# A change to a kernel

A Trainium2 kernel in raw Bass. Each change is traced through the code before it is run; then its result is given, and at the end why.

## The inputs

From the reference program:

~~~python
kernel_name = 'mk_xattn_ffn_d2_seqx_r8_ca89b7'
~~~

The reference program's inputs, by name, type and shape:

~~~text
x: float32 [64, 128, 128]
fside_BxSxS_0: float32 [64, 128, 128]
ctx_1024: float32 [64, 120, 128]
L0_xattn_Wq: float32 [128, 128]
L0_xattn_bq: float32 [128]
L0_xattn_Wk: float32 [128, 128]
L0_xattn_bk: float32 [128]
L0_xattn_Wv: float32 [128, 128]
L0_xattn_bv: float32 [128]
L0_xattn_Wp: float32 [128, 128]
L0_xattn_bp: float32 [128]
L0_ffn_wqkv: float32 [24, 128]
L0_ffn_w1: float32 [8, 704, 128]
L0_ffn_w2: float32 [8, 128, 352]
L1_xattn_W_q: float32 [128, 128]
L1_xattn_b_q: float32 [128]
L1_xattn_W_k: float32 [128, 128]
L1_xattn_b_k: float32 [128]
L1_xattn_W_v: float32 [128, 128]
L1_xattn_b_v: float32 [128]
L1_xattn_W_o: float32 [128, 128]
L1_xattn_b_o: float32 [128]
L1_ffn_Wg: float32 [8, 128]
L1_ffn_bg: float32 [8]
L1_ffn_W1: float32 [8, 64, 128]
L1_ffn_W2: float32 [8, 128, 64]
~~~

## The kernel

This version passes the check below. Parts that the changes do not touch are left out, as marked.

~~~python
import concourse.bass as bass
from concourse import mybir
from contextlib import ExitStack, contextmanager
import numpy as np
F32 = mybir.dt.float32
BF16 = mybir.dt.bfloat16
I32 = mybir.dt.int32
ACT = mybir.ActivationFunctionType
ALU = mybir.AluOpType
AX = mybir.AxisListType
B, S, D = 64, 128, 128
H, DH = 16, 8
SC = 120
E = 8
GB = 4
NG = B // GB
# ... lines 17 to 30 left out
    def sem(name):
        held.append(nc.alloc_semaphore(tag + name))
        return held[-1]
# ... lines 34 to 36 left out
class Group:
    def __init__(self, pair, par):
        self.pair, self.par = pair, par
    def __add__(self, k):
        t = self.par + k
        return Group(self.pair + t // 2 if t // 2 else self.pair, t % 2)
    @property
    def n(self):
        return self.pair * 2 + self.par
    @property
    def exists(self):
        return not isinstance(self.pair, int) or 0 <= self.n < NG
def wait(eng, sem, value):
    if isinstance(value, int) and value <= 0:
        return
    eng.wait_ge(sem, value)
def wait_apart(eng, sem, value, passed):
    if isinstance(value, int):
        return wait(eng, sem, value)
    eng.wait_ge(sem, value)
    eng.sem_inc(passed, 1)
# ... lines 58 to 60 left out
def attention_layer(nc, x_in, x_out, side_t_in, ctx_in, ctx_t_in, layer, consts, route, stacks, ys=None, expert_w=None):
    first = layer == 0
# ... lines 63 to 71 left out
    ident, ident_bf, wq, wk, wv, wo, bq, bk, bv_bc, bo_bc, half_neg = consts
    q_scr = nc.dram_tensor(tag + "q_rows", (2, 2, NPART, NPART, DH, H, 2, S), BF16, kind="Internal").ap()
    k_scr = nc.dram_tensor(tag + "k_rows", (2, 2, NPART, DH, H, 2, NK), BF16, kind="Internal").ap()
    NX = 6 if first else 7
# ... lines 76 to 124 left out
    with ExitStack() as c:
        sb = lambda name, shape, dt=F32: c.enter_context(nc.sbuf_tensor(tag + name, shape, dt))
        pb = lambda name, shape, dt=F32: c.enter_context(nc.psum_tensor(tag + name, shape, dt))
        sem = c.enter_context(phase_semaphores(nc, tag))
        two = lambda f: [f(0), f(1)]
        x_t = [sb(f"x{i}", [S, GB, D]) for i in range(NX)]
# ... lines 131 to 133 left out
        mv = sb("mv", [S, GB, 2])
        rstd = sb("rstd", [S, GB])
        xn = sb("xn", [S, GB, D])
# ... lines 137 to 154 left out
        out_t = two(lambda p: sb(f"out{p}", [S, GB, D]))
# ... lines 156 to 160 left out
        x_loaded = two(lambda p: sem(f"x_loaded{p}"))
        src_loaded = [sem(f"src_loaded{i}") for i in range(NS)]
        if first:
            ctx_loaded, ctx_T_loaded = two(lambda p: sem(f"ctx_loaded{p}")), two(lambda p: sem(f"ctx_T_loaded{p}"))
            ctx_cast = sem("ctx_cast")
        stored = two(lambda p: sem(f"stored{p}"))
        if not first:
            routed_added = [two(lambda p: sem(f"routed_added{p}{k}")) for k in range(TOP)]
# ... lines 169 to 172 left out
        aggregated, rstd_ready, normed = sem("aggregated"), sem("rstd_ready"), sem("normed")
        stats_ready, eps_added = sem("stats_ready"), sem("eps_added")
        misc_filled, misc_emptied = sem("misc_filled"), two(lambda p: sem(f"misc_emptied{p}"))
        q_split, k_split, v_ctx_ready = sem("q_split"), sem("k_split"), sem("v_ctx_ready")
        res_ready, split_step = sem("res_ready"), sem("split_step")
        q_cleared, first_split, steps = sem("q_cleared"), sem("first_split"), [0]
        passed = sem("passed")
        stack_filled = two(lambda p: sem(f"stack_filled{p}"))
# ... lines 181 to 194 left out
        def emptied(eng, gj, name, b=0):
            n = job_done(gj, name, b) - 1
            if n >= 0:
                eng.wait_ge(misc_emptied[n % 2], n // 2 + 1)
        if first:
            rt = Router(nc, c, route, sem, out_t, passed, emptied)
# ... lines 201 to 204 left out
        def _(sp):
            def load_x(gl):
                q = gl.par
                emptied(sp, gl + -NX, "OP")
                if not first:
                    wait(sp, routed_added[0][q], gl.pair * 16)
                sp.dma_start(x_t[gl.n % NX][:], x_in[gl.n]).then_inc(x_loaded[q], 16)
# ... lines 212 to 222 left out
            def load_expert_weights():
                sp.wait_ge(max_filled, NG * GB * MT_PER_B)
                sp.wait_ge(sc_filled, NG * UPS * len(CHUNKS))
                sp.dma_start(stacks.w1(), expert_w[0]).then_inc(route.w1_loaded, 16)
                sp.dma_start(stacks.w2(), expert_w[1]).then_inc(route.w2_loaded, 16)
            def zero_spare_rows():
                for k in range(E):
                    sp.dma_start(route.xs[SPARE + k * S:SPARE + (k + 1) * S], route.zeros[:, E + k]).then_inc(route.zeroed, 16)
            def zero_end_rows():
                sp.wait_ge(route.ends_ready, 1)
                for e in range(E):
                    row = sp.value_load(route.end_row[0:1, e:e + 1], min_val=e * REGION, max_val=e * REGION + TOKENS)
                    sp.dma_start(route.xs[bass.ds(row, S)], route.zeros[:, e]).then_inc(route.zeroed, 16)
            def step(g):
# ... lines 237 to 246 left out
                def scratch_free(gs, pr):
                    if gs.exists:
                        wait(sp, st_loaded[gs.par][pr], (gs.pair + 1) * 16 * 2 * NPART)
# ... lines 250 to 268 left out
                def store(gs):
                    emptied(sp, gs, "OP")
                    sp.dma_start(x_out[gs.n], out_t[gs.par][:]).then_inc(stored[gs.par], 16)
# ... lines 272 to 322 left out
            sp.wait_ge(stored[0], NG // 2 * 16)
            sp.wait_ge(stored[1], NG // 2 * 16)
        @block.gpsimd
        def _(pool):
# ... lines 327 to 337 left out
            def fill_rest(p):
                nc.gpsimd.memset(k_st[p][:].rearrange("r t h b s -> r (t h b s)").bitcast(I32), ONE_ONE).then_inc(stack_filled[p], 1)
                pool.wait_ge(stack_filled[p], 1)
            def add_routed(g4, k):
                if not g4.exists:
                    return
                if k == 0:
                    pool.wait_ge(x_loaded[g4.par], (g4.pair + 1) * 16)
                else:
                    pool.wait_ge(routed_added[0][g4.par], (g4.pair + 1) * 16)
                rows = bass.ts(g4.n * TOP + k, S * GB)
                pool.dma_start(x_t[g4.n % NX][:], ys[rows].rearrange("(s b) d -> s b d", b=GB),
                               accum_op=ALU.add).then_inc(routed_added[k][g4.par], 16)
            def step(g):
# ... lines 352 to 357 stand in the diff
                        pool.wait_ge(ctx_cast, g2.n + 1)
                        split([kf[:], ctx_T[g2.par][:]], k_parts, k_split, (g2.n - 1) * 4)
                    if g3.exists:
                        wait_apart(pool, aggregated, g3.n + 1, passed)
                        nc.gpsimd.tensor_scalar(rstd[:], mv[:, :, 1], EPS, None, ALU.add).then_inc(eps_added, 1)
                        wait_apart(pool, eps_added, g3.n + 1, passed)
                        nc.gpsimd.tensor_tensor(rstd[:], rstd[:], half_neg[:], ALU.pow).then_inc(rstd_ready, 1)
                    if g1.exists:
                        wait_apart(pool, pv_done, (g1.n - 1) * UPS, passed)
                        wait_apart(pool, ctx_loaded[g1.par], (g1.pair + 1) * 16, passed)
                        nc.gpsimd.tensor_copy(
                            v_t[1][g1.par][:, :, :, 0:DH],
                            ctx_t[g1.par][:].rearrange("s b (h d) -> s b h d", d=DH)).then_inc(v_ctx_ready, 1)
                    if later:
# ... lines 372 to 393 stand in the diff
                        for b in range(GB):
# ... lines 395 to 405 stand in the diff
                        nc.gpsimd.tensor_scalar(rstd[:], mv[:, :, 1], EPS, None, ALU.add).then_inc(eps_added, 1)
                        wait(pool, eps_added, g3.n + 1)
                        nc.gpsimd.tensor_tensor(rstd[:], rstd[:], half_neg[:], ALU.pow).then_inc(rstd_ready, 1)
                    if g3.n == 0:
                        deviation()
                    if later:
                        emptied(pool, g2, "QP")
# ... lines 413 to 418 left out
                        split([kf[:]], k_parts, k_split, (g3.n - 1) * 4)
                    if g3.exists and g3.n > 0:
                        deviation()
                    add_routed(g + 4, 1)
                    if g.exists:
                        pool.wait_ge(normed, g.n + 1)
                        r = x_t[g.n % NX]
# ... lines 426 to 433 stand in the diff
            if first:
                rt.scattering_done(pool)
        @block.scalar
        def _(act):
            def evac(g, k, job):
                _, _, name, b = job
                gj = g + job_group(*job)
                act.wait_ge(misc_filled, job_no(g, k) + 1)
                misc, bank_emptied = misc_banks[job_no(g, k) % 2], misc_emptied[job_no(g, k) % 2]
                n0 = KEYS[0]
                by_batch = lambda n: misc[:, 0:GB * n].rearrange("r (b s) -> r b s", b=GB)
# ... lines 445 to 455 left out
                elif name == "MT":
                    pr = b // 2
                    if (gj + -1).exists:
                        act.wait_ge(shift_loaded[(gj + -1).par][pr], ((gj + -1).pair + 1) * 32)
# ... lines 460 to 472 left out
            def cast_context(g2):
                act.wait_ge(ctx_T_loaded[g2.par], (g2.pair + 1) * 16)
# ... lines 475 to 511 left out
        def _(dve):
# ... lines 513 to 516 left out
            def clear_rest(p):
                nc.vector.memset(q_st[p][:].rearrange("r t h b s -> r (t h b s)").bitcast(I32), 0).then_inc(q_cleared, 1)
            def set_ones(p):
                nc.vector.memset(k_st[p][:].rearrange("r t h b s -> r (t h b s)").bitcast(I32), ONE_ONE).then_inc(stack_filled[p], 1)
# ... lines 521 to 526 left out
            def evac(g, k, job):
# ... lines 528 to 530 left out
                misc, bank_emptied = misc_banks[job_no(g, k) % 2], misc_emptied[job_no(g, k) % 2]
                if name == "XT":
                    nc.vector.tensor_copy(xnT[:], misc[:]).then_inc(bank_emptied, 1)
                elif name == "VP":
                    n = KEYS[0]
                    wait(dve, pv_done, (gj.n - 1) * UPS)
                    nc.vector.tensor_tensor(
# ... lines 538 to 540 left out
                        ALU.add).then_inc(bank_emptied, 1)
                elif name == "OB":
# ... lines 543 to 547 left out
                    nc.vector.tensor_tensor(att[:, b], o_v[:, :, 0:DH], rden[:].unsqueeze(2).to_broadcast([S, H, DH]),
                                            ALU.mult).then_inc(bank_emptied, 1)
                elif name == "AT":
                    nc.vector.tensor_copy(attT[:], misc[:]).then_inc(bank_emptied, 1)
                elif name == "OP":
                    dve.wait_ge(res_ready, gj.n + 1)
                    wait(dve, stored[gj.par], gj.pair * 16)
                    nc.vector.tensor_tensor(out_t[gj.par][:].rearrange("s b d -> s (b d)"), misc[:],
                                            x_t[gj.n % NX][:].rearrange("s b d -> s (b d)"), ALU.add).then_inc(bank_emptied, 1)
            def statistics(g3, part):
                if part == 0:
                    if first:
                        dve.wait_ge(x_loaded[g3.par], (g3.pair + 1) * 16)
                    else:
                        dve.wait_ge(routed_added[1][g3.par], (g3.pair + 1) * 16)
                    wait(dve, aggregated, g3.n)
                if part < 2:
                    for b in range(2 * part, 2 * part + 2):
                        nc.vector.bn_stats(stats[:, b], x_t[g3.n % NX][:, b]).then_inc(stats_ready, 1)
                else:
                    wait_apart(dve, stats_ready, (g3.n + 1) * GB, passed)
                    if first:
                        wait(dve, normed, g3.n)
                    for b in range(GB):
                        last = nc.vector.bn_aggr(mv[:, b], stats[:, b])
                    last.then_inc(aggregated, 1)
            def normalise(g3, part):
                if part == 0:
                    dve.wait_ge(rstd_ready, g3.n + 1)
                    wait(dve, misc_filled, job_done(g3 + -1, "XT"))
                for b in range(2 * part, 2 * part + 2):
                    last = nc.vector.tensor_scalar(xn[:, b], x_t[g3.n % NX][:, b], mv[:, b, 0:1], rstd[:, b:b + 1],
                                                   ALU.subtract, ALU.mult)
                if part == 1:
                    last.then_inc(normed, 1)
            if first:
                INPUT_STAGES = {
                    (0, 3): (statistics, 0), (1, 0): (statistics, 1), (1, 1): (statistics, 2),}
            else:
                INPUT_STAGES = {(2, 0): (statistics, 0), (2, 1): (statistics, 1), (3, 0): (statistics, 2),
# ... lines 588 to 613 left out
            def split_first_group(g0):
                if first:
                    emptied(dve, g0, "KP")
                    dve.wait_ge(ctx_cast, 1)
                    split_first([kf[:], ctx_T[0][:]], k_parts, k_split)
                emptied(dve, g0, "QP")
                dve.wait_ge(k_split, 1)
                split_first([qf[:]], q_parts, q_split)
            def split_first_keys(g0):
                emptied(dve, g0, "KP")
                split_first([kf[:]], k_parts, k_split)
            def between(g, u, k):
                if (u, k) in INPUT_STAGES and (g + 3).exists:
                    stage, part = INPUT_STAGES[u, k]
                    stage(g + 3, part)
                if first and (u, k) in ROUTE_STAGES:
# ... lines 630 to 635 stand in the diff
                    clear_rest(1)
                    set_ones(1)
                if not first and g.n == -3:
                    split_first_keys(g + 3)
                if not first and g.n == -2:
                    split_first_group(g + 2)
                for u in range(UPS):
                    for what, i in UNIT:
                        if what == "job":
                            for k, j in jobs_at(g, u, i, ON_DVE):
                                evac(g, k, j)
                        elif what == "max":
                            if g1.exists:
                                row_maxima(g1, u // 2, (u % 2) * MT_PER_U + i)
                            between(g, u, i)
# ... lines 651 to 658 stand in the diff
            if first:
                rt.tile_table(dve)
        @block.tensor
        def _(pe):
            mm = nc.tensor.matmul
            def fill(g, k, job):
                _, _, name, b = job
                gj = g + job_group(*job)
                n = job_no(g, k)
                misc = misc_banks[n % 2]
                wait(pe, misc_emptied[n % 2], n // 2)
                if name in ("RX", "RQ", "RC"):
                    rt.fill(pe, gj, name, misc).then_inc(misc_filled, 1)
                    return
                if name == "XT":
                    pe.wait_ge(normed, gj.n + 1)
# ... lines 675 to 703 left out
            def scores(g, u, i):
# ... lines 705 to 707 left out
                if i == 0 and hf == 0 and b % 2 == 0:
                    pe.wait_ge(shift_loaded[p][b // 2], (g.pair + 1) * 32)
# ... lines 710 to 716 left out
            def max_tile(g, b, k):
                p = g.par
                i = mx_no(g, b, k)
                if k == 0 and b % 2 == 0:
                    pe.wait_ge(st_loaded[p][b // 2], (g.pair + 1) * 16 * 2 * NPART)
# ... lines 722 to 766 left out
def constants(nc, c, w_attn, b_attn, b_rows, wqkv_t, route):
    sb = lambda name, shape, dt=F32: c.enter_context(nc.sbuf_tensor("C_" + name, shape, dt))
    ident, ident_bf, half_neg = sb("ident", [128, 128]), sb("ident_bf", [128, 128], BF16), sb("half_neg", [S, GB])
    w, bias, bias_bc = sb("w", [D, 8, D]), sb("bias", [D, 4]), sb("bias_bc", [S, 4, D])
    route.ident, route.half_neg = ident, half_neg
    route.before, route.ones, route.wT = sb("before", [128, 128], BF16), sb("ones", [128, 128], BF16), sb("wT", [D, 3 * E])
    with ExitStack() as p:
        sem = p.enter_context(phase_semaphores(nc, "C_"))
# ... lines 775 to 777 left out
        def _(sp):
            sp.dma_start(bias[:], b_attn).then_inc(bias_loaded, 16)
            sp.dma_start(w[:], w_attn).then_inc(route.consts_loaded, 16)
            sp.dma_start(bias_bc[:], b_rows.unsqueeze(0).to_broadcast([S, 4, D])).then_inc(route.consts_loaded, 16)
            sp.dma_start(route.wT[:], wqkv_t).then_inc(route.consts_loaded, 16)
        @block.gpsimd
        def _(pool):
# ... lines 785 to 802 left out
            done(nc.gpsimd.iota(route.zeros[:, :, D + 1].bitcast(I32), pattern=[[S, 2 * E]], base=TOKENS * TOP,
                                channel_multiplier=1))
        @block.vector
        def _(dve):
            dve.wait_ge(made, 1)
            nc.vector.tensor_copy(ident_bf[:], ident[:])
            dve.wait_ge(bias_loaded, 16)
            for layer in range(2):
                nc.vector.tensor_scalar(bias[:, 2 * layer:2 * layer + 1], bias[:, 2 * layer:2 * layer + 1], float(DH) ** -0.5, None, ALU.mult)
    return [(ident, ident_bf, *(w[:, 4 * layer + i] for i in range(4)), bias[:, 2 * layer:2 * layer + 1],
             bias[:, 2 * layer + 1:2 * layer + 2], bias_bc[:, 2 * layer], bias_bc[:, 2 * layer + 1], half_neg) for layer in range(2)]
TOKENS = B * S
F = 352
# ... lines 816 to 821 stand in the diff
ROUTED_ROWS = SPARE + E * S
FC = (F + 127) // 128
FP = FC * 128
def loop_groups(eng, step):
    for n in range(-3, 2):
        step(Group(n // 2, n % 2))
    with eng.Fori(1, NG // 2 - 2) as pair:
        step(Group(pair, 0))
        step(Group(pair, 1))
    for n in range(NG - 4, NG + 2):
        step(Group(n // 2, n % 2))
class Router:
    def __init__(self, nc, c, route, sem, out_t, passed, emptied):
        self.nc, self.route = nc, route
        self.out_t, self.passed, self.emptied = out_t, passed, emptied
# ... lines 837 to 843 stand in the diff
        self.max, self.sum, self.weighted, self.logits = (sb(n, [S, GB, E]) for n in ("max", "sum", "weighted", "logits"))
        self.top, self.top_i = sb("top", [S, GB, 8]), sb("top_i", [S, GB, 8], mybir.dt.uint32)
        self.idx_f, self.gap, self.e2 = sb("idx_f", [S, GB, TOP]), sb("gap", [S, GB]), sb("e2", [S, GB])
        self.den, self.g0 = sb("den", [S, GB]), sb("g0", [S, GB])
        self.picked, self.picked_pos = sb("picked", [S, GB, TOP, E]), sb("picked_pos", [S, GB, TOP, E])
# ... lines 849 to 860 stand in the diff
        ins.then_inc(self.order, 1)
    def after(self, dve, g, result):
        wait_apart(dve, self.order, g.n * len(self.CHAIN) + self.CHAIN.index(result) + 1, self.passed)
    def statistics(self, dve, g, part):
        if part == 0:
            self.emptied(dve, g, "OP")
            wait(dve, self.aggregated, g.n)
        if part < 2:
            for b in range(2 * part, 2 * part + 2):
# ... lines 870 to 886 stand in the diff
            q, k = self.qkv[:, :, 0:E], self.qkv[:, :, E:2 * E]
            self.emptied(dve, g, "RQ")
            self.made(v.tensor_tensor(self.products[:], q.unsqueeze(3).to_broadcast(full),
                                      k.unsqueeze(2).to_broadcast(full), ALU.mult))
        elif part == 1:
            self.after(dve, g, "products")
            self.made(v.tensor_reduce(self.max[:], self.products[:], AX.X, ALU.max))
        else:
            self.after(dve, g, "max")
            v.tensor_tensor(self.products[:], self.products[:], self.max[:].unsqueeze(3).to_broadcast(full),
                            ALU.subtract).then_inc(self.shifted, 1)
    def weigh(self, dve, g, part):
        v, full = self.nc.vector, [S, GB, E, E]
        if part == 0:
            wait_apart(dve, self.exp_ready, g.n + 1, self.passed)
# ... lines 902 to 904 left out
    def form_logits(self, dve, g, part):
# ... lines 906 to 918 left out
    def pick(self, dve, g, part):
        v, picks = self.nc.vector, [S, GB, TOP, E]
        if part == 0:
            self.after(dve, g, "top")
            v.tensor_tensor(self.gap[:], self.top[:, :, 1], self.top[:, :, 0], ALU.subtract).then_inc(self.gap_ready, 1)
# ... lines 924 to 932 left out
        else:
            self.after(dve, g, "picked")
            v.tensor_tensor(self.hits[:], self.picked[:, :, 0], self.picked[:, :, 1], ALU.add).then_inc(self.hits_ready, 1)
    def form_slots(self, dve, g, part):
        v, picks = self.nc.vector, [S, GB, TOP, E]
        if part == 0:
            wait_apart(dve, self.e2_ready, g.n + 1, self.passed)
            v.tensor_scalar(self.den[:], self.e2[:], 1.0, None, ALU.add)
            self.emptied(dve, g, "RC")
            self.made(v.tensor_tensor(self.pos[:], self.ranks[:, 0:GB],
                                      self.route.count[:].unsqueeze(1).to_broadcast([S, GB, E]), ALU.add))
        elif part == 1:
            self.after(dve, g, "pos")
            v.tensor_tensor(self.route.count[:], self.route.count[:], self.ranks[:, GB], ALU.add)
            v.reciprocal(self.g0[:], self.den[:])
            self.made(v.tensor_tensor(self.picked_pos[:], self.picked[:], self.pos[:].unsqueeze(2).to_broadcast(picks), ALU.mult))
        elif part == 2:
            self.after(dve, g, "picked_pos")
# ... lines 951 to 961 stand in the diff
        def link(ins):
            links[0] += 1
            ins.then_inc(r.table_order, 1)
            dve.wait_ge(r.table_order, links[0])
        dve.wait_ge(self.order, NG * len(self.CHAIN))
        v.tensor_copy(r.end_row[:], r.count[0:1]).then_inc(r.ends_ready, 1)
        link(v.tensor_tensor(r.nf[:], r.count[:], r.region0[:], ALU.subtract))
        link(v.tensor_scalar(r.ni[:], r.nf[:], float(S - 1), None, ALU.add))
# ... lines 970 to 972 left out
        for e in range(1, E):
            link(v.tensor_tensor(r.te[:, e:e + 1], r.te[:, e - 1:e], r.ntf[:, e:e + 1], ALU.add))
# ... lines 975 to 983 left out
    def take(self, act, g, name, misc):
        if name == "RX":
            return self.nc.scalar.copy(self.xnT[:], misc[:])
        if name == "RQ":
            return self.nc.scalar.copy(self.qkv[:].rearrange("s b e -> s (b e)"), misc[:, 0:GB * 3 * E])
        return self.nc.scalar.copy(self.ranks[:].rearrange("s b e -> s (b e)"), misc[:, 0:(GB + 1) * E])
    def exponents(self, act, g):
        act.wait_ge(self.shifted, g.n + 1)
        self.nc.scalar.activation(self.exps[:], self.products[:], ACT.Exp).then_inc(self.exp_ready, 1)
    def gap_exponent(self, act, g):
        act.wait_ge(self.gap_ready, g.n + 1)
        self.nc.scalar.activation(self.e2[:], self.gap[:], ACT.Exp).then_inc(self.e2_ready, 1)
    def fill(self, pe, g, name, misc):
        mm = self.nc.tensor.matmul
# ... lines 998 to 1004 stand in the diff
                last = mm(misc[:, b * 3 * E:(b + 1) * 3 * E], self.xnT[:, b * S:(b + 1) * S], self.route.wT[:],
                          start=True, stop=True)
        else:
            pe.wait_ge(self.hits_ready, g.n + 1)
            hits = self.hits[:].rearrange("s b e -> s (b e)")
            for b in range(GB + 1):
                for earlier in range(b):
                    last = mm(misc[:, b * E:(b + 1) * E], self.route.ones[:], hits[:, earlier * E:(earlier + 1) * E],
                              start=(earlier == 0), stop=(b == GB and earlier == b - 1))
                if b < GB:
                    last = mm(misc[:, b * E:(b + 1) * E], self.route.before[:], hits[:, b * E:(b + 1) * E],
# ... lines 1016 to 1040 stand in the diff
    (6, 3): (1, Router.form_products, 0), (7, 1): (1, Router.form_products, 1), (7, 3): (1, Router.form_products, 2),
}
class Stacks:
    def __init__(self, nc, c):
        two = lambda name, columns: [c.enter_context(nc.sbuf_tensor(f"{name}{p}", [128, columns], BF16)) for p in range(2)]
        self.q, self.k = two("stack_q", 4 * H * S), two("stack_k", 4 * H * (S + SC))
    def of_queries(self, p):
# ... lines 1048 to 1056 left out
        sb = lambda name, shape, dt=F32: c.enter_context(nc.sbuf_tensor("route_" + name, shape, dt))
        sem = c.enter_context(phase_semaphores(nc, "route_"))
        self.consts_loaded, self.w1_loaded, self.w2_loaded = sem("consts_loaded"), sem("w1_loaded"), sem("w2_loaded")
        self.zeroed, self.ends_ready, self.table_order = sem("zeroed"), sem("ends_ready"), sem("table_order")
        self.xs = xs
        self.count, self.region0 = sb("count", [S, E]), sb("region0", [S, E])
        self.iota_e, self.iota_ei = sb("iota_e", [S, E]), sb("iota_ei", [S, E], I32)
        self.row_i = sb("row_i", [S, TOP, GB], I32)
# ... lines 1065 to 1071 left out
def expert_tiles(nc, ys, route, stacks):
    xs, tile_row, tile_expert = route.xs, route.tile_row, route.tile_expert
    with ExitStack() as c:
        sb = lambda name, shape, dt=F32: c.enter_context(nc.sbuf_tensor("M_" + name, shape, dt))
        pb = lambda name, shape, dt=F32: c.enter_context(nc.psum_tensor("M_" + name, shape, dt))
        sem = c.enter_context(phase_semaphores(nc, "M_"))
        two = lambda f: [f(0), f(1)]
        ident = route.ident
        W1, W2 = 2 * FP, FC * D
        w1_all, w2_all = stacks.w1(), stacks.w2()
        NX, NY, NW, PIECES = 6, 4, 3, 16
        w1 = [sb(f"w1_{i}", [D, W1]) for i in range(NW)]
        w2 = [sb(f"w2_{i}", [128, W2]) for i in range(NW)]
        x_t = [sb(f"x{i}", [S, ROW]) for i in range(NX)]
# ... lines 1086 to 1091 left out
        x_loaded = [sem(f"x_loaded{i}") for i in range(NX)]
# ... lines 1093 to 1106 left out
        def _(sp):
            sp.wait_ge(route.zeroed, 2 * E * 16)
            def step(t):
                tl = t + 3
                if has(tl):
                    if has(tl - NX):
                        sp.wait_ge(y_stored[(tl - NX) % NY], ((tl - NX) // NY + 1) * 16)
                    r = row_of(sp, tl)
                    sp.dma_start(x_t[tl % NX][:], xs[bass.ds(r, S)]).then_inc(x_loaded[tl % NX], 16)
            run(step)
        @block.gpsimd
        def _(pool):
            pool.wait_ge(route.w2_loaded, 16)
            def step(t):
                tw, ts = t + 2, t - 1
                if has(tw):
                    e_w = expert_of(pool, tw)
                    wait(pool, y_done, tw - NW + 1)
                    nc.gpsimd.tensor_copy(w2[tw % NW][:], w2_all[:, bass.ds(e_w * W2, W2)]).then_inc(w2_ready, 1)
                if has(ts):
                    pool.wait_ge(y_ready, ts + 1)
                    token_row = x_t[ts % NX][:, D + 1:D + 2].bitcast(mybir.dt.uint32)
                    nc.gpsimd.indirect_dma_start(
                        out=ys, out_offset=bass.IndirectOffsetOnAxis(ap=token_row, axis=0),
                        in_=y_t[ts % NY][:], in_offset=None).then_inc(y_stored[ts % NY], 16)
# ... lines 1132 to 1135 left out
        def _(pe):
            def step(t):
                tx, th, ty = t + 2, t + 1, t
                if has(tx):
                    p = tx % 2
                    pe.wait_ge(x_loaded[tx % NX], (tx // NX + 1) * 16)
                    wait(pe, xT_ready, tx - 1)
                    nc.tensor.transpose(ps_x[p][:, 0:S], x_t[tx % NX][:, 0:D], ident[:]).then_inc(x_turned, 1)
# ... lines 1144 to 1164 left out
        def _(act):
            act.wait_ge(route.w1_loaded, 16)
            def step(t):
                tw, th = t + 3, t + 1
                if has(tw):
                    e_w = expert_of(act, tw)
                    wait(act, g_done, tw - NW + 1)
                    nc.scalar.copy(w1[tw % NW][:], w1_all[:, bass.ds(e_w * W1, W1)]).then_inc(w1_ready, 1)
# ... lines 1173 to 1179 left out
        def _(dve):
# ... lines 1181 to 1186 left out
            def step(t):
# ... lines 1188 to 1193 left out
                if has(th):
# ... lines 1195 to 1198 left out
                    nc.vector.tensor_tensor(hT[p][:], act_a[p][:], ps_g[p][:, 0:FC * S], ALU.mult).then_inc(hT_ready, 1)
                if 0 <= t - PIECES < PIECES:
                    prepare_stacks(t - PIECES)
                if has(ty):
# ... lines 1203 to 1205 left out
                    nc.vector.tensor_scalar(y_t[ty % NY][:], ps_y[p][:, 0:D], x_t[ty % NX][:, D:D + 1], None,
                                            ALU.mult).then_inc(y_ready, 1)
            run(step)
R = 64
ER = E * R
SCALING = 2.0
def adapter_layer(nc, x_v, o_v, wg_t, bg, W1_t, W2_t):
    with ExitStack() as c:
        sb = lambda name, shape, dt=F32: c.enter_context(nc.sbuf_tensor("F_" + name, shape, dt))
        pb = lambda name, shape, dt=F32: c.enter_context(nc.psum_tensor("F_" + name, shape, dt))
        sem = c.enter_context(phase_semaphores(nc, "F_"))
        two = lambda f: [f(0), f(1)]
        ident, half_neg, euler = sb("ident", [128, 128]), sb("half_neg", [S, GB]), sb("euler", [S, GB])
# ... lines 1219 to 1221 left out
        x_t = two(lambda p: sb(f"x{p}", [S, GB, D]))
        res_t = two(lambda p: sb(f"res{p}", [S, GB, D]))
        stats, mv, rstd, xn = sb("stats", [S, GB, 6]), sb("mv", [S, GB, 2]), sb("rstd", [S, GB]), sb("xn", [S, GB, D])
# ... lines 1225 to 1227 left out
        diff, e2, den, gates = sb("diff", [S, GB]), sb("e2", [S, GB]), sb("den", [S, GB]), sb("gates", [S, GB, TOP])
# ... lines 1229 to 1232 left out
        out_t = two(lambda p: sb(f"out{p}", [S, GB, D]))
# ... lines 1234 to 1236 left out
        passed, order = sem("passed"), sem("order")
        x_loaded, res_loaded, stored = (two(lambda p: sem(f"{n}{p}")) for n in ("x_loaded", "res_loaded", "stored"))
# ... lines 1239 to 1248 left out
        def _(sp):
            def load_weights():
                sp.dma_start(wgT[:], wg_t).then_inc(loaded, 16)
                sp.dma_start(bg_bc[:], bg.unsqueeze(0).to_broadcast([S, E])).then_inc(loaded, 16)
                sp.dma_start(w1T[:], W1_t).then_inc(loaded, 16)
                sp.dma_start(w2T[:], W2_t).then_inc(loaded, 16)
            def step(g):
                g3, gm = g + 3, g + -1
                if g3.exists:
                    wait_apart(sp, normed, g3.n - 1, passed)
                    sp.dma_start(x_t[g3.par][:], x_v[g3.n]).then_inc(x_loaded[g3.par], 16)
# ... lines 1260 to 1264 left out
                if gm.exists:
                    wait_apart(sp, summed, (gm.n + 1) * GB, passed)
                    sp.dma_start(o_v[gm.n], out_t[gm.par][:]).then_inc(stored[gm.par], 16)
            loop_groups(sp, step)
            for p in range(2):
                sp.wait_ge(stored[p], NG // 2 * 16)
        @block.gpsimd
        def _(pool):
            nc.gpsimd.memset(half_neg[:], -0.5).then_inc(cleared, 1)
            pool.wait_ge(cleared, 1)
            nc.gpsimd.memset(ident[:], 0.0).then_inc(cleared, 1)
# ... lines 1276 to 1281 left out
            nc.gpsimd.memset(euler[:], float(np.e)).then_inc(cleared, 1)
            pool.wait_ge(cleared, 4)
            def step(g):
                g1, g2 = g + 1, g + 2
                if g2.exists:
                    wait_apart(pool, aggregated, g2.n + 1, passed)
                    nc.gpsimd.tensor_scalar(rstd[:], mv[:, :, 1], EPS, None, ALU.add).then_inc(eps_added, 1)
                    wait_apart(pool, eps_added, g2.n + 1, passed)
                    nc.gpsimd.tensor_tensor(rstd[:], rstd[:], half_neg[:], ALU.pow).then_inc(rstd_ready, 1)
                if g1.exists:
                    wait_apart(pool, gap_ready, g1.n + 1, passed)
                    nc.gpsimd.tensor_tensor(e2[:], euler[:], diff[:], ALU.pow).then_inc(e2_ready, 1)
            loop_groups(pool, step)
        @block.tensor
        def _(pe):
            pe.wait_ge(made, 1)
            def step(g):
                g1 = g + 1
                for b in range(GB):
                    if b == 0 and g1.exists:
                        pe.wait_ge(normed, g1.n + 1)
# ... lines 1303 to 1306 left out
                    if b == 1 and g1.exists:
# ... lines 1308 to 1310 left out
                        wait(pe, gap_ready, g1.n)
# ... lines 1312 to 1357 left out
        def _(dve):
            v_ = nc.vector
            dve.wait_ge(made, 2)
            def step(g):
                g1, g2 = g + 1, g + 2
                links = [0]
                def link(ins):
                    links[0] += 1
                    ins.then_inc(order, 1)
                    wait_apart(dve, order, g1.n * ORDER + links[0], passed)
# ... lines 1368 to 1421 left out
def encoder(nc, a, out):
    x1, x3 = (nc.dram_tensor(n, (NG, S, GB, D), F32, kind="Internal").ap() for n in ("x1", "x3"))
    xs = nc.dram_tensor("routed_in", (ROUTED_ROWS, ROW), F32, kind="Internal").ap()
    ys = nc.dram_tensor("routed_out", (TOKENS * TOP + 2 * E * S, D), F32, kind="Internal").ap()
    with ExitStack() as c:
        route, stacks = Route(nc, c, xs), Stacks(nc, c)
# ... lines 1428 to 1469 left out
~~~

## The check

Each version is built for the chip and then run in the instruction-level simulator with its race detector on. The run must end, and the outputs must be finite and agree with the reference within bounds. A version can fail by a data race, a semaphore race, a deadlock, NaN or inf, wrong values, a read of memory that it has not written, or a refusal by the build. The simulator fills memory that was never written with NaN and refuses most reads of bytes that still belong to an earlier tile.

## Change 1, to the kernel above

~~~diff
--- before.py
+++ after.py
@@ -352,6 +352,8 @@
                 g1, g2, g3 = g + 1, g + 2, g + 3
                 later = g2.exists and g2.n > 0
                 if first:
+                    if (g + -4).exists:
+                        rt.scatter(pool, g + -4, 1)
                     if later:
                         wait_apart(pool, q_split, g2.n, passed)
                         emptied(pool, g2, "KP")
@@ -372,22 +374,12 @@
                         emptied(pool, g2, "QP")
                         wait_apart(pool, k_split, g2.n + (1 if KP_FIRST else 0), passed)
                         split([qf[:]], q_parts, q_split, (g2.n - 1) * 4 + (2 if KP_FIRST else 0))
-                    late = g.n < NG
+                    if (g + -1).exists:
+                        rt.deviation(pool, g + -1)
+                        if g.n < NG:
+                            rt.normalise(pool, nc.gpsimd, g + -1, 0)
                     if g.n <= NG and (g + -3).exists:
                         rt.scatter(pool, g + -3, 0)
-                    if g.n == NG:
-                        rt.scatter(pool, g + -3, 1)
-                    if g.exists:
-                        pool.wait_ge(normed, g.n + 1)
-                        r = x_t[g.n % NX]
-                        nc.gpsimd.tensor_tensor(r[:], r[:], bo_bc[:].unsqueeze(1).to_broadcast([S, GB, D]),
-                                                ALU.add).then_inc(res_ready, 1)
-                    if (g + -1).exists:
-                        rt.deviation(pool, g + -1)
-                    if (g + -1).exists and late:
-                        rt.normalise(pool, nc.gpsimd, g + -1, 0)
-                    if late and (g + -3).exists:
-                        rt.scatter(pool, g + -3, 1)
                     if g3.exists:
                         pool.wait_ge(rstd_ready, g3.n + 1)
                         wait(pool, misc_filled, job_done(g2, "XT"))
@@ -395,11 +387,17 @@
                             last = nc.gpsimd.tensor_scalar(xn[:, b], x_t[g3.n % NX][:, b], mv[:, b, 0:1], rstd[:, b:b + 1],
                                                            ALU.subtract, ALU.mult)
                         last.then_inc(normed, 1)
-                    if (g + -2).exists and g.n >= NG:
+                    if g.exists:
+                        pool.wait_ge(normed, g.n + 1)
+                        r = x_t[g.n % NX]
+                        nc.gpsimd.tensor_tensor(r[:], r[:], bo_bc[:].unsqueeze(1).to_broadcast([S, GB, D]),
+                                                ALU.add).then_inc(res_ready, 1)
+                    if g.n == NG:
+                        rt.scatter(pool, g + -2, 0)
+                    if g.n == NG + 1:
+                        rt.scatter(pool, g + -3, 1)
                         for k in range(TOP):
                             rt.scatter(pool, g + -2, k)
-                    if (g + -1).exists and late:
-                        rt.normalise(pool, nc.gpsimd, g + -1, 1)
                 else:
                     def deviation():
                         wait(pool, aggregated, g3.n + 1)
@@ -426,8 +424,8 @@
                         nc.gpsimd.tensor_tensor(r[:], r[:], bo_bc[:].unsqueeze(1).to_broadcast([S, GB, D]),
                                                 ALU.add).then_inc(res_ready, 1)
             if first:
-                for p in range(2):
-                    nc.gpsimd.memset(rt.xn[p][:, :, :, D:ROW], 0.0)
+                for rows in rt.xn:
+                    nc.gpsimd.memset(rows[:, :, D:ROW], 0.0)
                 fill_rest(0)
                 pool.wait_ge(route.consts_loaded, 48)
             run_steps(pool, step, LAST_STEP)
@@ -630,6 +628,10 @@
                     behind, stage, part = ROUTE_STAGES[u, k]
                     if (g + -behind).exists:
                         stage(rt, dve, g + -behind, part)
+                if first and (g.n, u, k) == (NG + 1, 2, 1):
+                    rt.regate(dve, g + -3, 0)
+                if first and (g.n, u, k) == (NG + 1, 5, 3):
+                    rt.normalise(dve, nc.vector, g + -2, 1)
             def step(g):
                 g1 = g + 1
                 if first and g.n == -1:
@@ -651,8 +653,7 @@
                     if u % 4 == 3 and g1.exists:
                         shift_parts(g1, u // 4)
                     if first and (g.n, u) == (NG, 4):
-                        for k in range(TOP):
-                            rt.normalise(dve, nc.vector, g + -1, k)
+                        rt.normalise(dve, nc.vector, g + -1, 0)
                 if first and g.n == -2:
                     split_first_group(g + 2)
             run_steps(dve, step, LAST_STEP)
@@ -816,6 +817,8 @@
 TOP = 2
 REGION = TOKENS + S
 ROW = D + 4
+RING = 3
+GATE_COLUMNS = 2
 TILES = TOKENS * TOP // S + E - 1
 TILE_COLUMNS = (TILES + S - 1) // S
 SPARE = E * REGION
@@ -837,7 +840,8 @@
         sb = lambda name, shape, dt=F32: c.enter_context(nc.sbuf_tensor("R_" + name, shape, dt))
         two = lambda f: [f(0), f(1)]
         self.stats, self.mv, self.rstd = sb("stats", [S, GB, 6]), sb("mv", [S, GB, 2]), sb("rstd", [S, GB])
-        self.xn = two(lambda p: sb(f"xn{p}", [S, TOP, GB, ROW]))
+        self.xn = [sb(f"xn{i}", [S, GB, ROW]) for i in range(RING)]
+        self.second = two(lambda p: sb(f"second{p}", [S, GB, 2]))
         self.xnT, self.qkv = sb("xnT", [D, GB * S]), sb("qkv", [S, GB, 3 * E])
         self.products = sb("products", [S, GB, E, E])
         self.exps = sb("exps", [S, GB, E, E])
@@ -849,12 +853,17 @@
         self.hits = sb("hits", [S, GB, E], BF16)
         self.ranks, self.pos = sb("ranks", [S, GB + 1, E]), sb("pos", [S, GB, E])
         self.slot_f = sb("slot_f", [S, GB, TOP])
-        self.slot = two(lambda p: sb(f"slot{p}", [S, GB, TOP], mybir.dt.uint32))
+        self.slot = [sb(f"slot{i}", [S, GB, TOP], mybir.dt.uint32) for i in range(RING)]
         (self.stats_ready, self.aggregated, self.eps_added, self.rstd_ready, self.normed, self.shifted, self.exp_ready,
-         self.gap_ready, self.e2_ready, self.hits_ready, self.slot_ready, self.order, self.copied) = (sem("R_" + n) for n in (
-             "stats_ready", "aggregated", "eps_added", "rstd_ready", "normed", "shifted", "exp_ready", "gap_ready",
-             "e2_ready", "hits_ready", "slot_ready", "order", "copied"))
-        self.scattered = two(lambda p: two(lambda k: sem(f"R_scattered{p}{k}")))
+         self.gap_ready, self.e2_ready, self.hits_ready, self.slot_ready, self.order, self.copied, self.regated) = (
+             sem("R_" + n) for n in (
+                 "stats_ready", "aggregated", "eps_added", "rstd_ready", "normed", "shifted", "exp_ready", "gap_ready",
+                 "e2_ready", "hits_ready", "slot_ready", "order", "copied", "regated"))
+        self.scattered = [two(lambda k: sem(f"R_scattered{i}{k}")) for i in range(RING)]
+    def rows(self, g, k):
+        return (g.n + 1) % RING if k and g.n == NG - 1 else g.n % RING
+    def scatters_of(self, i, k, before):
+        return sum(self.rows(Group(n // 2, n % 2), k) == i for n in range(before)) * GB * 16
     CHAIN = ("products", "max", "weighted", "reciprocals", "logits", "top", "top_index", "index", "picked",
              "pos", "picked_pos", "slots")
     def made(self, ins):
@@ -870,17 +879,25 @@
                 self.nc.vector.bn_stats(self.stats[:, b], self.out_t[g.par][:, b]).then_inc(self.stats_ready, 1)
         else:
             wait_apart(dve, self.stats_ready, (g.n + 1) * GB, self.passed)
-            wait(dve, self.copied, g.n)
+            wait(dve, self.normed, g.n)
             for b in range(GB):
                 last = self.nc.vector.bn_aggr(self.mv[:, b], self.stats[:, b])
             last.then_inc(self.aggregated, 1)
     def normalise(self, eng, vec, g, k):
         eng.wait_ge(self.rstd_ready, g.n + 1)
-        wait(eng, self.scattered[g.par][k], g.pair * GB * 16)
+        i = self.rows(g, k)
+        wait(eng, self.scattered[i][1], self.scatters_of(i, 1, g.n))
         for b in range(GB):
-            last = vec.tensor_scalar(self.xn[g.par][:, k, b, 0:D], self.out_t[g.par][:, b], self.mv[:, b, 0:1],
+            last = vec.tensor_scalar(self.xn[i][:, b, 0:D], self.out_t[g.par][:, b], self.mv[:, b, 0:1],
                                      self.rstd[:, b:b + 1], ALU.subtract, ALU.mult)
+        if k:
+            eng.wait_ge(self.slot_ready, g.n + 1)
+            last = vec.tensor_copy(self.xn[i][:, :, D:D + GATE_COLUMNS], self.second[g.par][:])
         last.then_inc(self.copied if k else self.normed, 1)
+    def regate(self, dve, g, part):
+        i = self.rows(g, 0)
+        dve.wait_ge(self.scattered[i][0], self.scatters_of(i, 0, g.n + 1))
+        self.nc.vector.tensor_copy(self.xn[i][:, :, D:D + GATE_COLUMNS], self.second[g.par][:]).then_inc(self.regated, 1)
     def form_products(self, dve, g, part):
         v, full = self.nc.vector, [S, GB, E, E]
         if part == 0:
@@ -951,11 +968,13 @@
             self.made(v.tensor_reduce(self.slot_f[:], self.picked_pos[:], AX.X, ALU.add))
         else:
             self.after(dve, g, "slots")
-            v.tensor_copy(self.xn[g.par][:, 0, :, D], self.g0[:])
-            v.tensor_tensor(self.xn[g.par][:, 1, :, D], self.e2[:], self.g0[:], ALU.mult)
-            v.tensor_scalar(self.xn[g.par][:, :, :, D + 1].bitcast(I32), self.route.row_i[:], float(g.n * TOP * GB * S),
-                            None, ALU.add)
-            v.tensor_copy(self.slot[g.par][:], self.slot_f[:]).then_inc(self.slot_ready, 1)
+            second = self.second[g.par][:]
+            first = self.xn[self.rows(g, 0)][:, :, D:D + GATE_COLUMNS]
+            v.tensor_copy(first[:, :, 0], self.g0[:])
+            v.tensor_tensor(second[:, :, 0], self.e2[:], self.g0[:], ALU.mult)
+            for k, columns in enumerate((first, second)):
+                v.tensor_scalar(columns[:, :, 1].bitcast(I32), self.route.row_i[:, k], float(g.n * TOP * GB * S), None, ALU.add)
+            v.tensor_copy(self.slot[g.n % RING][:], self.slot_f[:]).then_inc(self.slot_ready, 1)
     def tile_table(self, dve):
         v, r = self.nc.vector, self.route
         links = [0]
@@ -998,7 +1017,7 @@
         if name == "RX":
             pe.wait_ge(self.normed, g.n + 1)
             for b in range(GB):
-                last = self.nc.tensor.transpose(misc[:, b * S:(b + 1) * S], self.xn[g.par][:, 0, b, 0:D], self.route.ident[:])
+                last = self.nc.tensor.transpose(misc[:, b * S:(b + 1) * S], self.xn[self.rows(g, 0)][:, b, 0:D], self.route.ident[:])
         elif name == "RQ":
             self.emptied(pe, g, "RX")
             for b in range(GB):
@@ -1016,25 +1035,30 @@
                               start=(b == 0), stop=True)
         return last
     def deviation(self, pool, g):
-        wait(pool, self.copied, g.n)
+        wait(pool, self.normed, g.n)
         wait_apart(pool, self.aggregated, g.n + 1, self.passed)
         self.nc.gpsimd.tensor_scalar(self.rstd[:], self.mv[:, :, 1], EPS, None, ALU.add).then_inc(self.eps_added, 1)
         wait_apart(pool, self.eps_added, g.n + 1, self.passed)
         self.nc.gpsimd.tensor_tensor(self.rstd[:], self.rstd[:], self.route.half_neg[:], ALU.pow).then_inc(self.rstd_ready, 1)
     def scatter(self, pool, g, k):
         pool.wait_ge(self.slot_ready, g.n + 1)
-        pool.wait_ge(self.copied, g.n + 1)
+        pool.wait_ge(self.normed, g.n + 1)
+        if k and g.n == NG - 1:
+            pool.wait_ge(self.copied, 1)
+        elif k:
+            pool.wait_ge(self.regated, g.n + 1)
+        i = self.rows(g, k)
         for b in range(GB):
             self.nc.gpsimd.indirect_dma_start(
-                out=self.route.xs, out_offset=bass.IndirectOffsetOnAxis(ap=self.slot[g.par][:, b, k:k + 1], axis=0),
-                in_=self.xn[g.par][:, k, b], in_offset=None).then_inc(self.scattered[g.par][k], 16)
+                out=self.route.xs, out_offset=bass.IndirectOffsetOnAxis(ap=self.slot[g.n % RING][:, b, k:k + 1], axis=0),
+                in_=self.xn[i][:, b], in_offset=None).then_inc(self.scattered[i][k], 16)
     def scattering_done(self, pool):
-        for p in range(2):
+        for i in range(RING):
             for k in range(TOP):
-                pool.wait_ge(self.scattered[p][k], NG // 2 * GB * 16)
+                pool.wait_ge(self.scattered[i][k], self.scatters_of(i, k, NG))
 ROUTE_STAGES = {
     (0, 1): (2, Router.weigh, 0), (0, 3): (2, Router.weigh, 1), (1, 0): (2, Router.form_logits, 0),
-    (1, 2): (2, Router.form_logits, 1), (2, 0): (2, Router.form_logits, 2), (2, 2): (2, Router.pick, 0),
+    (1, 1): (4, Router.regate, 0), (1, 2): (2, Router.form_logits, 1), (2, 0): (2, Router.form_logits, 2), (2, 2): (2, Router.pick, 0),
     (2, 3): (2, Router.pick, 1), (3, 0): (2, Router.pick, 2), (3, 1): (1, Router.statistics, 0),
     (3, 2): (1, Router.statistics, 1), (3, 3): (1, Router.statistics, 2), (4, 0): (2, Router.form_slots, 0),
     (4, 2): (2, Router.form_slots, 1), (5, 0): (2, Router.form_slots, 2), (5, 1): (2, Router.form_slots, 3),
~~~

### Trace

1. The diff, hunk by hunk.
 - Pool `step`: `rt.scatter(g-4, 1)` becomes the first item. `rt.deviation` and `rt.normalise(..., 0)` move ahead of `scatter(g-3, 0)`. The residual add moves after attention's `normed`. The tail gets new scatters at g.n == NG and NG+1.
 - Pool preamble: columns D:ROW of each `rt.xn` buffer are zeroed.
 - DVE `between`: `regate` of group g-3 at (NG+1,2,1), and `normalise(...,1)` of group g-2 at (NG+1,5,3). The u == 4 hook keeps only k = 0.
 - Constants RING = 3 and GATE_COLUMNS = 2.
 - Router: `xn` becomes three [S,GB,ROW] buffers, with new `second` (two) and three `slot` buffers, `regated`, six `scattered` semaphores, `rows` and `scatters_of`.
 - Router `statistics` and `deviation` wait on `normed`, not `copied`. `normalise` takes ring waits, and `regate` is new.
 - `form_slots`, the RX fill, `scatter`, `scattering_done` and `ROUTE_STAGES` follow the new layout.

2. Can `g.n % RING` index a Python list? This layer already uses `x_t[g.n % NX]` on a list, so g.n is an int here. NG = 64/4 = 16. The ring uses 3·4·132·4 = 6336 bytes per partition against 2·2·4·132·4 = 8448 before. `second` adds 64 and `slot` 32, so space shrinks. Three more semaphores are needed in total; the full count is not printed.

3. Pool tail, by step.
 - Step 15: scatter(11,1), then (12,0).
 - Step 16: (12,1), (13,0) by `g.n <= NG`, then (14,0).
 - Step 17: (13,1) at the top, then (14,1), (15,0), (15,1).
 - Each group goes once per k, provided step 17 is the last. `LAST_STEP` is not printed; the old code also sent group 15 at step 17, which needs that step.

4. Ring reuse, middle trip. Group 5 uses buffer 2: normalise at step 6, gates at step 7 (5,1), scatter k=0 at step 8, regate at step 9 (1,1), scatter k=1 at step 9. Group 8 normalises into buffer 2 at pool step 9. It waits `scattered[2][1]` >= `scatters_of(2,1,8)`; groups 2 and 5 give 2·64 = 128, exactly all issued. Scatter(5,1) waited `regated` >= 6, and regate(5) waited `scattered[2][0]` >= 128, so that one wait covers the k=0 DMAs too. The matmul read of the buffer (RX) precedes `slot_ready`, which both scatters wait for.

5. Does the gate write of group 8 in DVE `form_slots` race with the DMA of scatter(5,1)? Pool normalise(8) waits for that DMA and increments `normed`. The RX fill waits `normed`, and DVE `form_products` waits `emptied(..., "RQ")` behind it. The write is ordered after the DMA. The same path orders it after the preamble memset on the first trips, and orders the rewriting of `slot[2]`.

6. `second` has only two buffers. Group 5's is written at step 7 (5,1) and read by regate at step 9 (1,1). Group 7 overwrites the same parity at step 9 (5,1), after that read, which DVE's own waits on `order` in between cover. The read-after-write is covered: regate waits for scatter(5,0), which waited `slot_ready` >= 6. At the end, regate(13) reads `second[1]` at (1,1), form_slots(15) rewrites it at (5,1), and normalise(15,1) reads it at (5,3) after `eng.wait_ge(self.slot_ready, g.n + 1)`.

7. Group 15. `rows(15,0)` = 0 and `rows(15,1)` = 16 % 3 = 1. normalise(15,0) on DVE at step 16 waits `scattered[0][1]` >= 320 (groups 0,3,6,9,12); scatter(12,1) opens pool step 16. normalise(15,1) waits `scattered[1][1]` >= 320 (1,4,7,10,13); scatter(13,1) opens pool step 17. Scatter(15,1) waits `copied` >= 1, the single increment. Final totals: scattered[0][0] 384, [0][1] 320, [1][0] 320, [1][1] 384, [2][*] 320. `scattering_done` computes the same values from `rows`.

8. `regated`: groups 0..13 by `ROUTE_STAGES` at (1,1), group 14 at (17,2,1), so 15 in all. Scatter(14,1) waits for 15. regate(14) waits `scattered[2][0]` >= 320, and scatter(14,0) was issued in pool step 16.

9. Could pool's new first wait close a cycle? At step g pool waits for DVE (1,1) of step g. That DVE point waits for scatter(g-4,0), from pool step g-1. Before it, DVE needs attention's `normed` >= g+3, also from pool step g-1. The row maxima of g+1 need splits of pool step g-1. Does a KP evacuation before (1,1) need this step's split? `split_first_group(g + 2)` at step -2 shows that KP and QP of g+2 belong to step g, so their reuse of `kf` and `qf` depends on the splits of g+1, one pool step earlier. The job table itself is not printed.

10. Pool step g-1 before its scatter waits for `aggregated` of group g-2, from DVE step g-1 (3,3), and for scatter(g-5,1) at its own top. Both are earlier than DVE (1,1) of step g. In step 17 pool waits for DVE (1,1), (2,1), (5,1), (5,3) in that order, and DVE waits only for scatters already issued. No cycle appears.

11. The residual add now follows `rt.deviation`, which waits for DVE (3,3) of the same step. Does OP need `res_ready` of group g before that? Router `statistics` at (3,1) handles g-1 after its OP, and the u == 4 hook at step 16 handles group 15, so OP of g-1 runs in step g. Its residual came from pool step g-1. That closes.

12. `mv` and `rstd` lost their `copied` guard. Apart from Router `deviation` itself, their only reader for groups 0..14 is now the k=0 normalise, and both writers wait `normed` >= g.n. Group 15's second read has no later writer. `out_t[g.par]` is overwritten by OP(n+2); DVE has by then waited Router `normed` >= n+1 in `statistics` of n+1. Router `normed` is incremented by pool 15 times and by DVE once; DVE first waits `rstd_ready` >= 16, behind pool's `normed` >= 15 wait.

13. Semaphores shared by four DMAs: the Trainium skill on DMA warns that partial counts from a later DMA can satisfy a wait. Here every wait is for the full total issued so far, and the next scatter on that semaphore sits behind `regated`, or behind a normalise that follows the wait. It closes.

14. Values. `regate` copies gate and row index together as fp32; the index is an int32 bit pattern, a subnormal float. Could it be flushed? The Trainium skill describes stream conversion to fp32 but states no flush for a same-dtype copy, so some risk stays. The integers are small, so none is a NaN pattern. `row_i[:, k]` is [S,GB], matching `columns[:, :, 1]`. Columns D+2 and D+3 keep their zeros. Operands are SBUF on DVE, starting at partition 0, with legal dtypes.

15. Weighing: no definite fault is found. The riskiest new access is regate's overwrite of the gate columns under the k=0 scatter, closed by `dve.wait_ge(self.scattered[i][0], self.scatters_of(i, 0, g.n + 1))`. Residual doubt lies in the subnormal copy and the unprinted job table. The forecast is a pass.

Verdict before the run: it passes the check (chance of passing: 82 in 100).

### Result

The version passed the check. It also gave the right result on a Trainium2 chip.

## Why change 1 passed

A near version failed with a data race:

~~~text
RaceCondition: Single-core race (core 0)
WRITE(R_slot0) without proper synchronization with prior op READ(R_slot0) that updates L0_R_scattered01 to 16, but this WRITE only waited on L0_R_scattered01 >= 0.
Prior Instruction I-1098 :  PL DMACopy out=[dt.float32@routed_in_set:[[132, 67584], [1, 132]]] in=[dt.float32@R_xn0_set:[[528, 128], [1, 132]], dt.uint32@R_slot0_set+1:[[8, 128], [1, 1]], R[Pool_last_index_1096]] queue=qPoolDynamic mode=Copy oob_is_err=True cce_op=AluOpType.bypass single_packet=False ant_dge_precooked=False  update:S[L0_R_scattered01]+=16
[cut]
~~~

From that version to this one (the hunks that bear on the fault; 4 others are left out):

~~~diff
--- before.py
+++ after.py
@@ -853,5 +854,5 @@
         self.ranks, self.pos = sb("ranks", [S, GB + 1, E]), sb("pos", [S, GB, E])
         self.slot_f = sb("slot_f", [S, GB, TOP])
-        self.slot = two(lambda p: sb(f"slot{p}", [S, GB, TOP], mybir.dt.uint32))
+        self.slot = [sb(f"slot{i}", [S, GB, TOP], mybir.dt.uint32) for i in range(RING)]
         (self.stats_ready, self.aggregated, self.eps_added, self.rstd_ready, self.normed, self.shifted, self.exp_ready,
          self.gap_ready, self.e2_ready, self.hits_ready, self.slot_ready, self.order, self.copied, self.regated) = (
@@ -971,5 +975,5 @@
             for k, columns in enumerate((first, second)):
                 v.tensor_scalar(columns[:, :, 1].bitcast(I32), self.route.row_i[:, k], float(g.n * TOP * GB * S), None, ALU.add)
-            v.tensor_copy(self.slot[g.par][:], self.slot_f[:]).then_inc(self.slot_ready, 1)
+            v.tensor_copy(self.slot[g.n % RING][:], self.slot_f[:]).then_inc(self.slot_ready, 1)
     def tile_table(self, dve):
         v, r = self.nc.vector, self.route
@@ -1047,5 +1051,5 @@
         for b in range(GB):
             self.nc.gpsimd.indirect_dma_start(
-                out=self.route.xs, out_offset=bass.IndirectOffsetOnAxis(ap=self.slot[g.par][:, b, k:k + 1], axis=0),
+                out=self.route.xs, out_offset=bass.IndirectOffsetOnAxis(ap=self.slot[g.n % RING][:, b, k:k + 1], axis=0),
                 in_=self.xn[i][:, b], in_offset=None).then_inc(self.scattered[i][k], 16)
     def scattering_done(self, pool):
~~~

The rule comes from the message: a write by DVE needs a wait that covers the earlier DMA read. For groups 0 to 13 the k = 1 scatter of group n is delayed to pool step n+4.

In the near version, `self.slot[g.par]` makes group 2 rewrite slot0 in `form_slots` at DVE step 4, (5,1). Scatter(0,1), issued in pool step 4, reads the same buffer. DVE's `regate` waits only for `scattered[0][0]`. Group 2's `normalise` waits for `scattered[2][1]` at 0, so nothing covers `scattered[0][1]`. That matches the message: the prior read is `R_slot0_set+1` with `L0_R_scattered01` going to 16, and the write waited only on >= 0.

With `self.slot[g.n % RING]`, the next writer of slot 0 is group 3, at DVE step 5. Before it, `normalise(3, 0)` executes `wait(eng, self.scattered[i][1], self.scatters_of(i, 1, g.n))`, which is 64, all four DMAs of scatter(0,1). Its `normed` increment reaches DVE through RX and RQ. The k = 0 reads are covered because scatter(0,1) waits for `regated`, and `regate` waits for `scattered[0][0]`.

In the kernel before the change, the two calls of `normalise` for a group waited, one each, for the two k semaphores of the same parity, which protected the two-buffer slot.

The trace in hindsight. The forecast was right. Steps 4 and 5 decided it: the 128 wait and its path to DVE also order "the rewriting of `slot[2]`". Steps 3 and 9 rest on the unprinted `LAST_STEP` and job table. The chip's right result settles step 14's doubt about copying the index bits as fp32 for this kernel, and the simulator pass settles the unprinted semaphore and job-table doubts for the check.

To carry over. When a deferred DMA reads a payload buffer and an index buffer, check that the index buffer rotates with the same period as the buffer whose reuse wait covers that DMA, and follow that wait to the engine that rewrites it.
